# A change to a kernel

A Trainium2 kernel in Tile for eight cores. Each change is traced through the code before it is run; then its result is given, and at the end why.

## The inputs

From the reference program:

~~~python
kernel_name = 'mk_adaln_d1_jaxref_r4_e1bc7a'
_drawn_inputs = setup_float32
def setup_float32(seed: int=0):
    np.random.seed(seed)
    _w = jnp.asarray
    def _L0_attn_setup():
        import jax, jax.numpy as jnp
        import numpy as np
        B, S, HID = (4, 256, 256)
        H, D = (16, 64)
        NEG_INF = -10000000000.0
        def rope_alternate(inputs, position, min_timescale=1.0, max_timescale=10000.0):
            d = inputs.shape[-1]
            half = d // 2
            fraction = 2.0 * jnp.arange(half, dtype=jnp.float32) / d
            timescale = min_timescale * (max_timescale / min_timescale) ** fraction
            sinusoid = position[:, :, None, None] / timescale
            sin, cos = (jnp.sin(sinusoid), jnp.cos(sinusoid))
            first, second = jnp.split(inputs, 2, axis=-1)
            return jnp.concatenate([(first * cos - second * sin).astype(inputs.dtype), (second * cos + first * sin).astype(inputs.dtype)], axis=-1)
        key = jax.random.key(0)
        k1, k2, k3 = jax.random.split(key, 3)
        x = jax.random.normal(k1, (B, S, HID), dtype=jnp.float32)
        wqkv = jax.random.normal(k2, (HID, 3 * H * D), dtype=jnp.float32) * (1.0 / np.sqrt(HID))
        wo = jax.random.normal(k3, (H * D, HID), dtype=jnp.float32) * (1.0 / np.sqrt(H * D))
        return {'x': x, 'wqkv': wqkv, 'wo': wo}
    _L0_attn_in = _L0_attn_setup()
    def _L0_ffn_setup():
        import jax, jax.numpy as jnp
        import numpy as np
        NUM_EXPERTS = 8
        HIDDEN = 256
        FFN = 1024
        BATCH = 2
        SEQ = 512
        key = jax.random.key(0)
        k_x, k_g, k_u, k_d = jax.random.split(key, 4)
        scale_in = 1.0 / np.sqrt(HIDDEN)
        scale_mid = 1.0 / np.sqrt(FFN)
        return {'hidden_states': jax.random.normal(k_x, (BATCH, SEQ, HIDDEN), dtype=jnp.float32), 'Wg': jax.random.normal(k_g, (NUM_EXPERTS, HIDDEN, FFN), dtype=jnp.float32) * scale_in, 'Wu': jax.random.normal(k_u, (NUM_EXPERTS, HIDDEN, FFN), dtype=jnp.float32) * scale_in, 'Wd': jax.random.normal(k_d, (NUM_EXPERTS, FFN, HIDDEN), dtype=jnp.float32) * scale_mid}
    _L0_ffn_in = _L0_ffn_setup()
    _L0_c = _w((lambda *s: np.random.randn(*s).astype(np.float32) * 0.05)(8, 256))
    _L0_wmod = _w((lambda *s: np.random.randn(*s).astype(np.float32) * 0.05)(256, 6 * 256) * 256 ** (-0.5))
    _d = {'L0_attn_x': _L0_attn_in['x'], 'L0_attn_wqkv': _L0_attn_in['wqkv'], 'L0_attn_wo': _L0_attn_in['wo'], 'L0_ffn_Wg': _L0_ffn_in['Wg'], 'L0_ffn_Wu': _L0_ffn_in['Wu'], 'L0_ffn_Wd': _L0_ffn_in['Wd'], 'L0_c': _L0_c, 'L0_wmod': _L0_wmod}
    _x0 = _d['L0_attn_x']
    _d['L0_attn_x'] = jax.random.normal(jax.random.fold_in(jax.random.key(0), 1), (8, 512, 256), dtype=_x0.dtype)
    del _x0
    return _d
def setup_float32(seed=0):
    import zlib
    import numpy as np
    out = dict(_drawn_inputs(seed))
    spreads = {}
    factors = {}
    for name, (base, spread) in spreads.items():
        noise = np.random.default_rng([zlib.crc32(name.encode()), seed]).standard_normal(out[name].shape)
        drawn = base * np.exp(spread * noise) if base else spread * noise
        out[name] = jnp.asarray(drawn.astype(out[name].dtype))
    for name, factor in factors.items():
        out[name] = (out[name] * factor).astype(out[name].dtype)
    return out
def setup_inputs():
    return {k: jnp.asarray(v).astype(jnp.bfloat16) for k, v in setup_float32(0).items()}
~~~

## The kernel

This version passes the check below.

~~~python
import contextlib
import numpy as np
import ml_dtypes
import concourse.bass as bass
import concourse.tile as tile
from concourse import mybir
BF16 = mybir.dt.bfloat16
F32 = mybir.dt.float32
ALU = mybir.AluOpType
ACTF = mybir.ActivationFunctionType
P = 128
S = 512
NB = 4
HID = 256
KC = 2
H = 16
D = 64
FQ = H * D
E = 8
FFN = 1024
FT = FFN // P
EPS = 1e-5
def input_shard_spec():
    b = ("core_a", "core_b", "hbm")
    return {"L0_attn_x": (b, None, None), "L0_c": (b, None)}
def _rope_tables():
    half = D // 2
    fraction = 2.0 * np.arange(half, dtype=np.float64) / D
    timescale = 10000.0**fraction
    ang = np.arange(S, dtype=np.float64)[None, :] / timescale[:, None]
    cos, sin = np.cos(ang), np.sin(ang)
    ct = np.concatenate([cos] * 4, axis=0)
    st = np.concatenate([sin] * 4, axis=0)
    t = np.stack([ct, st, -st], axis=1).reshape(P, 3, 2, S // 2)
    return np.ascontiguousarray(t.transpose(0, 2, 1, 3)).reshape(P, 3 * S).astype(ml_dtypes.bfloat16)
class DstSplit:
    def __init__(self, parts):
        self.parts = parts
    def __getitem__(self, key):
        p, k, cols = key
        n = S // len(self.parts)
        a = cols.start // n
        return self.parts[a][p, k, cols.start - a * n : cols.stop - a * n]
def kernel(tc, ins, outs):
    nc = tc.nc
    x_d, wqkv_d, wo_d = ins["L0_attn_x"], ins["L0_attn_wqkv"], ins["L0_attn_wo"]
    wg_d, wu_d, wd_d = ins["L0_ffn_Wg"], ins["L0_ffn_Wu"], ins["L0_ffn_Wd"]
    c_d, wmod_d = ins["L0_c"], ins["L0_wmod"]
    out = outs[0]
    rope_d = nc.inline_tensor(_rope_tables(), name="rope_tables")
    with contextlib.ExitStack() as stack:
        stack.enter_context(tc.manual_schedule())
        cp = stack.enter_context(tc.sbuf_pool(name="const", bufs=1))
        ps = stack.enter_context(tc.psum_pool(name="ps", bufs=1))
        def bank(tag, shape, dtype, bufs=1):
            return ps.tile(shape, dtype, name=tag, tag=tag, bufs=bufs)
        x_sb = cp.tile([P, NB, HID], BF16, name="x_sb")
        c_sb = cp.tile([P, KC], BF16, name="c_sb")
        wmod_sb = cp.tile([P, KC, 6 * HID], BF16, name="wmod_sb", tag="W6")
        wqkv_sb = cp.tile([P, KC, 3 * FQ], BF16, name="wqkv_sb", tag="W12")
        rope_sb = cp.tile([P, 2, 3, S // 2], BF16, name="rope_sb")
        wo_sb = cp.tile([P, FT, HID], BF16, name="wo_sb")
        def load_x(eng, hb):
            eng.dma_start(out=x_sb[:, 2 * hb : 2 * hb + 2], in_=x_d[0, hb * 256 : (hb + 1) * 256].rearrange("(i p) d -> p i d", p=P))
        def load_wmod(eng, lo, hi):
            eng.dma_start(out=wmod_sb[:, :, lo:hi], in_=wmod_d[:, lo:hi].rearrange("(k p) f -> p k f", p=P))
        def load_wqkv(eng, lo, hi):
            eng.dma_start(out=wqkv_sb[:, :, lo:hi], in_=wqkv_d[:, lo:hi].rearrange("(k p) f -> p k f", p=P))
        def load_rope(a):
            nc.sync.dma_start(out=rope_sb[:, a], in_=rope_d[:, a * 3 * S // 2 : (a + 1) * 3 * S // 2].rearrange("p (t s) -> p t s", t=3))
        load_x(nc.sync, 0)
        nc.scalar.dma_start(out=c_sb[:], in_=c_d[0].rearrange("(k p) -> p k", p=P))
        load_wmod(nc.sync, 0, 512)
        load_wqkv(nc.sync, FQ, FQ + S)
        load_wqkv(nc.sync, 0, S)
        load_rope(0)
        load_wqkv(nc.sync, FQ + S, 2 * FQ)
        load_wqkv(nc.sync, S, FQ)
        load_x(nc.sync, 1)
        load_wqkv(nc.sync, 2 * FQ, 3 * FQ)
        load_wmod(nc.sync, 512, 1536)
        load_rope(1)
        nc.sync.dma_start(out=wo_sb[:], in_=wo_d.rearrange("(k p) f -> p k f", p=P))
        wg_sb = [cp.tile([P, KC, FFN], BF16, name=f"wg{e}") for e in range(E)]
        wu_sb = [cp.tile([P, KC, FFN], BF16, name=f"wu{e}") for e in range(E)]
        wd_sb = [cp.tile([P, FT, HID], BF16, name=f"wd{e}") for e in range(E)]
        def load_expert(e, what):
            dst, src = ((wg_sb, wg_d), (wu_sb, wu_d), (wd_sb, wd_d))[what]
            nc.sync.dma_start(out=dst[e][:], in_=src[e].rearrange("(k p) f -> p k f", p=P))
        for what in range(3):
            load_expert(0, what)
        wsrc = cp.tile([P, S], BF16, name="wsrc", tag="M1")
        keep = lambda n=1: warm_up(n, None)
        nc.vector.memset(wsrc[:], 0.0)
        ident = cp.tile([P, P], BF16, name="ident")
        nc.gpsimd.memset(ident[:], 0.0)
        nc.gpsimd.affine_select(out=ident[:], in_=ident[:], compare_op=ALU.not_equal, fill=1.0, base=0, pattern=[[-1, P]], channel_multiplier=1)
        mask = cp.tile([P, S], BF16, name="mask")
        nc.gpsimd.memset(mask[:], 0.0)
        nc.gpsimd.affine_select(out=mask[:, S - P : S], in_=mask[:, S - P : S], compare_op=ALU.is_ge, fill=-8e10, base=0, pattern=[[-1, P]], channel_multiplier=1)
        mhalf = cp.tile([P, NB], F32, name="mhalf")
        nc.gpsimd.memset(mhalf[:], -0.5)
        wk = stack.enter_context(tc.sbuf_pool(name="work", bufs=2))
        st = cp.tile([P, NB, 6], F32, name="st")
        mv = cp.tile([P, 2, NB, 2], F32, name="mv")
        rs = cp.tile([P, 2, NB], F32, name="rs")
        def layer_norm_T(src, blocks, dstT, which):
            layer_norm_stats(src, blocks, which)
            layer_norm_apply(src, blocks, dstT, which)
        def layer_norm_stats(src, blocks, which):
            b0, b1 = blocks[0], blocks[-1] + 1
            for b in blocks:
                sb = wk.tile([P, 6], F32, name="bst", tag="bst")
                nc.vector.bn_stats(sb[:], src[:, b, :])
                nc.vector.bn_aggr(mv[:, which, b, :], sb[:])
            nc.vector.tensor_scalar(rs[:, which, b0:b1], in0=mv[:, which, b0:b1, 1], scalar1=EPS, scalar2=None, op0=ALU.add)
            nc.gpsimd.tensor_tensor(rs[:, which, b0:b1], in0=rs[:, which, b0:b1], in1=mhalf[:, b0:b1], op=ALU.pow)
        def layer_norm_x(src, b, which, tag="mx"):
            xn = wk.tile([P, HID], BF16, name="xn")
            nc.vector.tensor_scalar(xn[:], in0=src[:, b, :], scalar1=mv[:, which, b, 0:1], scalar2=rs[:, which, b : b + 1], op0=ALU.subtract, op1=ALU.mult)
            tp = bank(tag, [P, KC, P], BF16, 2 if tag in "gu" else 1)
            for k in range(KC):
                nc.tensor.transpose(tp[:, k, :], xn[:, k * P : (k + 1) * P], ident[:])
            return tp
        def layer_norm_affine(tp, b, dstT, which, on_dve=False):
            for k in range(KC):
                if on_dve:
                    nc.vector.tensor_scalar(dstT[:, k, b * P : (b + 1) * P], in0=tp[:, k, :], scalar1=modT[which][:, 2 + k : 3 + k], scalar2=modT[which][:, k : k + 1], op0=ALU.mult, op1=ALU.add)
                    continue
                nc.scalar.activation(dstT[:, k, b * P : (b + 1) * P], tp[:, k, :], ACTF.Identity, scale=modT[which][:, 2 + k : 3 + k], bias=modT[which][:, k : k + 1])
        def layer_norm_apply(src, blocks, dstT, which, tag="mx"):
            for b in blocks:
                layer_norm_affine(layer_norm_x(src, b, which, tag), b, dstT, which)
        HS = S // 2
        qT = [cp.tile([P, H // 4, 2, HS], BF16, name=f"qT{a}") for a in range(2)]
        kT = [cp.tile([P, H // 4, 2, HS], BF16, name=f"kT{a}") for a in range(2)]
        v_sb = [cp.tile([P, H, D + 1], BF16, name=f"v{b}", tag=f"v{b}") for b in range(NB)]
        for b in range(NB):
            nc.gpsimd.memset(v_sb[b][:, :, D : D + 1], 1.0)
        hT = [cp.tile([P, KC, HS], BF16, name=f"hT{a}") for a in range(2)]
        h2T = [cp.tile([P, KC, P], BF16, name=f"h2T{b}") for b in range(NB)]
        x1 = [cp.tile([P, HID], F32, name=f"x1{b}") for b in range(NB)]
        def qk_unit(a, which, tg, dve_add=False, tag="g"):
            dst, base = ((kT[a], FQ), (qT[a], 0))[which]
            A = bank(tag, [P, 2, HS], F32, 2)
            for s_ in range(2):
                c0 = base + (2 * tg + s_) * P
                for k in range(KC):
                    nc.tensor.matmul(A[:, s_, :], lhsT=wperm[:, k, c0 : c0 + P], rhs=hT[a][:, k, :], start=(k == 0), stop=(k == KC - 1))
            a_sb = wk.tile([P, 2, HS], BF16, name="a_sb", tag="hh", bufs=4)
            nc.scalar.copy(a_sb[:], A[:])
            def rope():
                t1 = wk.tile([P, 2, HS], BF16, name="t1", tag="s")
                t2 = wk.tile([P, 2, HS], BF16, name="t2", tag="u_sb")
                nc.vector.tensor_tensor(t1[:], in0=a_sb[:], in1=rope_sb[:, a, 0, :].unsqueeze(1).to_broadcast([P, 2, HS]), op=ALU.mult)
                nc.vector.tensor_tensor(t2[:], in0=a_sb[:], in1=rope_sb[:, a, 1:3, :], op=ALU.mult)
                (nc.vector if dve_add else nc.gpsimd).tensor_tensor(dst[:, tg, :, :], in0=t1[:], in1=t2[:, ::-1, :], op=ALU.add)
            return rope
        def v_unit(b, hh):
            a = b // 2
            vp = bank("g", [P, S], F32, 2)
            for k in range(KC):
                nc.tensor.matmul(vp[:], lhsT=hT[a][:, k, (b % 2) * P : (b % 2 + 1) * P], rhs=wqkv_sb[:, k, 2 * FQ + hh * S : 2 * FQ + (hh + 1) * S], start=(k == 0), stop=(k == KC - 1))
            eng = nc.scalar.copy if b < 2 or (b + hh) % 2 else nc.vector.tensor_copy
            eng(v_sb[b][:, hh * 8 : (hh + 1) * 8, :D], vp[:].rearrange("p (h d) -> p h d", d=D))
        GH = 4
        class Attn:
            def __init__(self, i, wide, late=99):
                self.i, self.W = i, (i + 1) * P
                self.wide, self.late = wide, late
                self.nmax = wk.tile([P, H], F32, name="nmax")
                self.rc = wk.tile([P, H], F32, name="rc")
                self.cx = wk.tile([P, H, D], BF16, name="cx", bufs=1)
                self.lgs, self.mls, self.pTs, self.cps = {}, {}, {}, {}
            def mx(self, shape, dtype):
                return bank("acc" if self.wide and shape[1] == GH else "mx", shape, dtype)
            def lg(self, p):
                i, W = self.i, self.W
                if i == 0 and p in (1, 3):
                    banks = [bank(t, [P, S], F32) for t in ("mx", "acc")]
                elif self.wide and p % 2 and p < self.late:
                    banks = [bank("u", [P, S], F32, 2) for _ in range(2)]
                else:
                    banks = [bank(f"lg{o}", [P, S], F32) for o in range(2)]
                tg, j0 = p // 2, (p % 2) * 2
                for half in range((i + 2) // 2):
                    c0, c1 = half * HS, min(W, (half + 1) * HS)
                    for s_ in range(2):
                        for o in range(2):
                            r0 = (j0 + o) * 32
                            nc.tensor.matmul(banks[o][:, c0:c1], lhsT=qT[i // 2][r0 : r0 + 32, tg, s_, (i % 2) * P : (i % 2 + 1) * P], rhs=kT[half][r0 : r0 + 32, tg, s_, : c1 - c0], start=(s_ == 0), stop=(s_ == 1), tile_position=(r0, 0))
                self.lgs[p] = banks
            def ttr(self, p):
                W = self.W
                if self.wide:
                    pair = wk.tile([P, 2, HS], F32, name="mlp", tag="ml")
                    tiles = [pair[:, o, :] for o in range(2)]
                else:
                    tiles = [wk.tile([P, S], F32, name="ml", tag="ml") for o in range(2)]
                for o, lg in enumerate(self.lgs.pop(p)):
                    h = 2 * p + o
                    nc.vector.tensor_tensor_reduce(out=tiles[o][:, :W], in0=lg[:, :W], in1=mask[:, S - W : S], scale=-0.125, scalar=3.0e38, op0=ALU.add, op1=ALU.min, accum_out=self.nmax[:, h : h + 1])
                    self.mls[h] = tiles[o]
            def ex(self, p):
                i, W = self.i, self.W
                if p % 2 == 0:
                    self.pr = wk.tile([P, GH, W], BF16, name="pr", tag="pr")
                for o in range(2):
                    h = 2 * p + o
                    nc.scalar.activation(self.pr[:, h % GH, :], self.mls.pop(h)[:, :W], ACTF.Exp, scale=-1.0, bias=self.nmax[:, h : h + 1])
                if p % 2:
                    pT = wk.tile([P, GH * (i + 1), P], BF16, name="pT", tag="t" if self.wide and p % 4 == 1 else "pT")
                    nc.sync.dma_start_transpose(pT[:], self.pr[:].rearrange("p g w -> p (g w)"))
                    next_load(self, p)
                    self.pTs[p // 2] = pT
            def pv(self, g, tag=None):
                i, pT = self.i, self.pTs.pop(g)
                cps = bank(tag, [P, GH, D + 1], F32) if tag else self.mx([P, GH, D + 1], F32)
                for j in range(GH):
                    h = g * GH + j
                    for kb in range(i + 1):
                        nc.tensor.matmul(cps[:, j, :], lhsT=pT[:, j * (i + 1) + kb, :], rhs=v_sb[kb][:, h, :], start=(kb == 0), stop=(kb == i))
                self.cps[g] = cps
            def cxn(self, g):
                cps = self.cps.pop(g)
                sl = slice(g * GH, (g + 1) * GH)
                nc.vector.reciprocal(self.rc[:, sl], cps[:, :, D])
                nc.vector.tensor_tensor(self.cx[:, sl, :], in0=cps[:, :, :D], in1=self.rc[:, sl].unsqueeze(2).to_broadcast([P, GH, D]), op=ALU.mult)
            def ctp(self, g):
                cxf = self.cx[:].rearrange("p h d -> p (h d)")
                ctp = self.mx([P, 2, P], BF16)
                if g == 0:
                    self.cxT = wk.tile([P, FT, P], BF16, name="cxT", bufs=1)
                for k in range(2):
                    nc.tensor.transpose(ctp[:, k, :], cxf[:, (2 * g + k) * P : (2 * g + k + 1) * P], ident[:])
                nc.scalar.copy(self.cxT[:, 2 * g : 2 * g + 2], ctp[:])
            def wo(self):
                i = self.i
                wop = bank("u", [P, HID], F32, 2) if self.wide else bank("mx", [P, HID], F32)
                for k in range(FT):
                    nc.tensor.matmul(wop[:], lhsT=self.cxT[:, k, :], rhs=wo_sb[:, k, :], start=(k == 0), stop=(k == FT - 1))
                self.wop = wop
            def res(self):
                i, wop = self.i, self.wop
                nc.vector.tensor_tensor(x1[i][:], in0=wop[:], in1=x_sb[:, i, :], op=ALU.add)
                layer_norm_stats(X1(), [i], 1)
        class X1:
            def __getitem__(self, key):
                return x1[key[1]][:, :]
        LAG = 2
        class Ffn:
            def __init__(self, units):
                self.units = units
                self.hh, self.acc = {}, {}
                self.seen = {}
            def up(self, n):
                blk, e, f = self.units[n]
                g = bank("g", [P, 4, P], F32, 2)
                u = bank("u", [P, 4, P], F32, 2)
                for dstp, w in ((g, wg_sb[e]), (u, wu_sb[e])):
                    for j in range(4):
                        for k in range(KC):
                            nc.tensor.matmul(dstp[:, j, :], lhsT=w[:, k, (f + j) * P : (f + j + 1) * P], rhs=h2T[blk][:, k, :], start=(k == 0), stop=(k == KC - 1))
                self.g, self.u = g, u
                self.t = wk.tile([P, 4, P], F32, name="t")
                nc.scalar.activation(self.t[:], g[:], ACTF.Tanh, scale=0.5)
            def gate(self, n, pool_h):
                s = wk.tile([P, 4, P], BF16, name="s")
                hh = wk.tile([P, 4, P], BF16, name="hh", bufs=4)
                if pool_h:
                    u_sb = wk.tile([P, 4, P], BF16, name="u_sb")
                    nc.scalar.copy(u_sb[:], self.u[:])
                nc.vector.scalar_tensor_tensor(s[:], in0=self.t[:], scalar=1.0, in1=self.g[:], op0=ALU.add, op1=ALU.mult)
                if pool_h:
                    nc.gpsimd.tensor_tensor(hh[:], in0=s[:], in1=u_sb[:], op=ALU.mult)
                else:
                    nc.vector.tensor_tensor(hh[:], in0=s[:], in1=self.u[:], op=ALU.mult)
                self.hh[n] = hh
            def down(self, n):
                if n < 0:
                    return
                blk, e, f = self.units[n]
                hh = self.hh.pop(n)
                a = blk // 2
                first = a not in self.acc
                if first:
                    self.acc[a] = bank(("acc", "lg0")[a], [P, 2, HID], F32)
                self.seen[blk] = self.seen.get(blk, 0) + 1
                for j in range(4):
                    nc.tensor.matmul(self.acc[a][:, blk % 2, :], lhsT=hh[:, j, :], rhs=wd_sb[e][:, f + j, :], start=(first and j == 0), stop=(self.seen[blk] == 2 * E and j == 3), skip_group_check=True)
        mines = {}
        def finish_blocks(acc, blocks, tag, last=False):
            nb = len(blocks)
            a = blocks[0] // 2
            if a not in mines:
                mines[a] = cp.tile([P, 2, HID], BF16, name=f"mine{a}", tag=f"M{a}")
            c0 = blocks[0] % 2
            mine = mines[a][:, c0 : c0 + nb, :]
            for b in blocks:
                tmp = wk.tile([P, HID], F32, name="tmp2", tag="tmp", bufs=1)
                nc.vector.tensor_tensor(tmp[:], in0=acc[:, b % 2, :], in1=gates[:, 1, :], op=ALU.mult)
                nc.vector.tensor_tensor(mines[a][:, b % 2, :], in0=tmp[:], in1=x1[b][:], op=ALU.add)
            every = cp.tile([P, 8, nb * HID], BF16, name=f"every{blocks[0]}", tag=tag)
            with tc.collective(replica_groups=[list(range(8))], shared_outs=[every[:]], sems=1) as cc:
                (recv,) = cc.sems
                inc = cc.remote_dma_broadcast_einops(every[:], mine.rearrange("p b d -> p (b d)"), remote_sem=recv, repeat="R p f -> S p R f")
                cc.wait_inc(recv, inc, acquire=[every[:]])
            r0 = blocks[0] * P
            for q in range(2):
                for b in range(nb):
                    (nc.scalar if last and q else nc.sync).dma_start(out=out[q * 4 : q * 4 + 4, r0 + b * P : r0 + (b + 1) * P].rearrange("r p d -> p r d"), in_=every[:, q * 4 : q * 4 + 4, b * HID : (b + 1) * HID])
        warm = bank("acc", [P, S], F32)
        def warm_up(n, warm=warm):
            warm = warm or bank("g", [P, S], F32, 2)
            for _ in range(n):
                nc.tensor.matmul(warm[:], lhsT=wsrc[:, :P], rhs=wsrc[:], start=True, stop=True)
        warm_up(8)
        layer_norm_stats(x_sb, [0, 1], 0)
        sc = cp.tile([P, KC], BF16, name="sc")
        scb = cp.tile([P, 2, KC, P], BF16, name="scb", tag="M0")
        modT = [cp.tile([P, 4], F32, name=f"modT{j}") for j in range(2)]
        gates = cp.tile([P, 2, HID], F32, name="gates")
        if True:
            th = wk.tile([P, KC], F32, name="th", bufs=1)
            nc.scalar.activation(th[:], c_sb[:], ACTF.Tanh, scale=0.5)
            tw = wk.tile([P, KC], F32, name="tw", bufs=1)
            nc.vector.scalar_tensor_tensor(tw[:], in0=th[:], scalar=1.0, in1=c_sb[:], op0=ALU.add, op1=ALU.mult)
            nc.vector.tensor_scalar(sc[:], in0=tw[:], scalar1=0.5, scalar2=None, op0=ALU.mult)
            lo = wk.tile([P, KC], F32, name="lo", bufs=1)
            nc.vector.scalar_tensor_tensor(lo[:], in0=tw[:], scalar=0.5, in1=sc[:], op0=ALU.mult, op1=ALU.subtract)
            nc.vector.tensor_copy(scb[:, 0], sc[:].unsqueeze(2).to_broadcast([P, KC, P]))
            nc.vector.tensor_copy(scb[:, 1], lo[:].unsqueeze(2).to_broadcast([P, KC, P]))
        def mod_columns(j0, vecs):
            mp = bank("mx", [P, 4], F32)
            for j, vec in enumerate(vecs):
                for hh in range(KC):
                    for k in range(KC):
                        nc.tensor.matmul(mp[:, 2 * j + hh : 2 * j + hh + 1], lhsT=wmod_sb[:, k, vec * HID + hh * P : vec * HID + hh * P + P], rhs=sc[:, k : k + 1], start=(k == 0), stop=(k == KC - 1))
            m = modT[j0 // 4]
            nc.vector.tensor_copy(m[:, 0:2], mp[:, 0:2])
            nc.vector.tensor_scalar(m[:, 2:4], in0=mp[:, 2:4], scalar1=1.0, scalar2=None, op0=ALU.add)
        mod_columns(0, (0, 1))
        warm_up(3)
        tps = [layer_norm_x(x_sb, b, 0, f"lg{b}") for b in range(2)]
        warm_up(4)
        wperm = cp.tile([P, KC, 2 * FQ], BF16, name="wperm", tag="W8")
        def build_wperm(base, hf, eng):
            c0 = base + hf * S
            for k in range(KC):
                src = wqkv_sb[:, k, c0 : c0 + S].rearrange("p (g j s c) -> p s g j c", g=2, j=4, s=2)
                dst = wperm[:, k, c0 : c0 + S].rearrange("p (g s j c) -> p s g j c", g=2, s=2, j=4)
                for s_ in range(2):
                    eng.tensor_copy(dst[:, s_], src[:, s_])
        def gate_mm(j):
            vec = (2, 5)[j]
            gp = bank("g", [P, HID], F32, 2)
            for q in range(2):
                for k in range(KC):
                    nc.tensor.matmul(gp[:], lhsT=scb[:, q, k, :], rhs=wmod_sb[:, k, vec * HID : (vec + 1) * HID], start=(q == 0 and k == 0), stop=(q == 1 and k == KC - 1))
            nc.scalar.copy(gates[:, j, :], gp[:])
        def gate_fix(j):
            g_ = gates[:, j, :]
            sg = wk.tile([P, HID], F32, name="sg", tag="tmp", bufs=1)
            nc.gpsimd.tensor_scalar(sg[:], in0=g_, scalar1=0.0, scalar2=2.0, op0=ALU.is_ge, op1=ALU.mult)
            nc.gpsimd.tensor_scalar(sg[:], in0=sg[:], scalar1=-1.0, scalar2=None, op0=ALU.add)
            nc.gpsimd.tensor_tensor(g_, in0=sg[:], in1=g_, op=ALU.mult)
            nc.gpsimd.tensor_scalar(g_, in0=g_, scalar1=0.25, scalar2=(1.0 if j == 0 else 0.5), op0=ALU.max, op1=ALU.mult)
            nc.gpsimd.tensor_tensor(g_, in0=sg[:], in1=g_, op=ALU.mult)
        def fold_gate():
            for k in range(0, FT, 2):
                w = wo_sb[:, k : k + 2, :]
                nc.gpsimd.tensor_tensor(w, in0=w, in1=gates[:, 0, :].unsqueeze(1).to_broadcast([P, 2, HID]), op=ALU.mult)
        loads = [(e, w) for e in range(1, E) for w in range(3)]
        def slot_load():
            load_expert(*loads.pop(0))
        def next_load(at, p):
            n = (1, 1, 0, 0)[at.i]
            for _ in range(n):
                if loads:
                    load_expert(*loads.pop(0))
        build_wperm(FQ, 0, nc.vector)
        build_wperm(0, 0, nc.gpsimd)
        build_wperm(FQ, 1, nc.gpsimd)
        build_wperm(0, 1, nc.gpsimd)
        for b in range(2):
            layer_norm_affine(tps[b], b, DstSplit(hT), 0, b == 1)
        K, Q = 0, 1
        pend = []
        def unit(a, which, tg, dve_add=False, tag="g"):
            pend.append(qk_unit(a, which, tg, dve_add, tag))
        def flush(n=1):
            for _ in range(n):
                if pend:
                    pend.pop(0)()
        at0, at1 = Attn(0, True), Attn(1, True, 4)
        ats = [(at0, p) for p in range(8)] + [(at1, p) for p in range(8)]
        def lg_idx(n):
            if n < 16:
                ats[n][0].lg(ats[n][1])
        unit(0, K, 0, True)
        unit(0, Q, 0, True, "u")
        flush()
        unit(0, K, 1)
        flush()
        unit(0, Q, 1, False, "u")
        lg_idx(0)
        flush()
        unit(0, K, 2, True)
        lg_idx(1)
        flush()
        unit(0, Q, 2, False, "u")
        at0.ttr(0)
        at0.ex(0)
        flush()
        unit(0, K, 3)
        at0.ttr(1)
        at0.ex(1)
        flush()
        lg_idx(2)
        unit(0, Q, 3, False, "u")
        lg_idx(3)
        at0.ttr(2)
        at0.ex(2)
        flush()
        v_unit(0, 0)
        at0.ttr(3)
        at0.ex(3)
        flush()
        lg_idx(4)
        v_unit(0, 1)
        lg_idx(5)
        seq = {}
        def at_idx(n, *fns):
            seq.setdefault(n, []).extend(fns)
        layer_norm_stats(x_sb, [2, 3], 0)
        gate_mm(0)
        gate_fix(0)
        fold_gate()
        at_idx(4, lambda: at0.pv(0), lambda: v_unit(1, 0))
        at_idx(5, lambda: at0.cxn(0), lambda: mod_columns(4, (3, 4)))
        at_idx(6, lambda: at0.pv(1), lambda: v_unit(1, 1))
        at_idx(7, lambda: at0.cxn(1), lambda: at0.ctp(0), keep)
        at_idx(8, lambda: at0.pv(2), keep)
        at_idx(9, lambda: at0.cxn(2), lambda: at0.ctp(1), keep)
        at_idx(10, lambda: at0.pv(3), lambda: at0.ctp(2), keep)
        at_idx(11, lambda: at0.cxn(3), lambda: at0.ctp(3), keep)
        at_idx(12, lambda: at0.wo(), lambda: layer_norm_apply(x_sb, [2], DstSplit(hT), 0, "g"), keep)
        at_idx(13, lambda: at0.res(), lambda: layer_norm_apply(X1(), [0], DstSplit(h2T), 1))
        NIDX = 14
        for n in range(4, NIDX):
            at, p = ats[n]
            at.ttr(p)
            if n + 2 < NIDX:
                lg_idx(n + 2)
            at.ex(p)
            for fn in seq.get(n, []):
                fn()
        at0.wide = at1.wide = False
        at2, at3 = Attn(2, False), Attn(3, False)
        FS = [0, 4]
        units = [(0, e, f) for e in range(6) for f in FS] + [(1, e, f) for e in range(6) for f in FS]
        units += [(b, e, f) for e in (6, 7) for b in (0, 1) for f in FS]
        units += [(b, e, f) for b in (2, 3) for e in range(E) for f in FS]
        ffn = Ffn(units)
        NP = len(units)
        front, back = {}, {}
        def at_slot(d, n, *fns):
            d.setdefault(n, []).extend(fns)
        def pair(at, p, n):
            at_slot(back, n, lambda: (at.lg(p), at.ttr(p)))
            at_slot(front, n + 1, lambda: at.ex(p))
        def fin(at, g, n):
            at_slot(back, n, lambda: (at.pv(g), at.cxn(g)))
            at_slot(back, n + 1, lambda: at.ctp(g))
        def close(at, i, n):
            at_slot(back, n, lambda: (at.wo(), at.res()))
            at_slot(back, n + 2, lambda: layer_norm_apply(X1(), [i], DstSplit(h2T), 1))
        def qk(which, tg, n):
            at_slot(back, n, lambda: (unit(1, which, tg, False, "gu"[which]), flush()))
        for n in range(13):
            at_slot(front, n, slot_load)
        pair(at1, 6, 0)
        pair(at1, 7, 1)
        fin(at1, 0, 0)
        fin(at1, 1, 2)
        fin(at1, 2, 4)
        fin(at1, 3, 6)
        close(at1, 1, 8)
        at_slot(back, 0, lambda: layer_norm_apply(x_sb, [3], DstSplit(hT), 0))
        qk(K, 0, 2)
        qk(Q, 0, 3)
        qk(K, 1, 5)
        qk(Q, 1, 7)
        qk(K, 2, 9)
        qk(Q, 2, 11)
        qk(K, 3, 13)
        qk(Q, 3, 15)
        for n, (b, hh) in zip((4, 6, 20, 22), ((2, 0), (2, 1), (3, 0), (3, 1))):
            at_slot(back, n, lambda b=b, hh=hh: v_unit(b, hh))
        s2 = [8, 9, 10, 11, 13, 14, 16, 17]
        s3 = [19, 21, 23, 24, 26, 27, 29, 30]
        for at, sl in ((at2, s2), (at3, s3)):
            for p in range(8):
                pair(at, p, sl[p])
                if p % 2:
                    fin(at, p // 2, sl[p] + 4)
            close(at, at.i, sl[7] + 6)
        at_slot(back, 33, lambda: gate_mm(1), lambda: gate_fix(1))
        at_slot(back, 42, lambda: finish_blocks(ffn.acc[0], [0, 1], "W12"))
        at_slot(back, 51, lambda: finish_blocks(ffn.acc[1], [2], "W8"))
        for n in range(NP):
            ffn.up(n)
            for fn in front.get(n, []):
                fn()
            ffn.gate(n, n < 36 and n % 4 != 3)
            ffn.down(n - LAG)
            for fn in back.get(n, []):
                fn()
        for n in range(NP - LAG, NP):
            ffn.down(n)
        finish_blocks(ffn.acc[1], [3], "W6", True)
~~~

## The check

Each version is built for the chip and then run in the instruction-level simulator with its race detector on. The run must end, and the outputs must be finite and agree with the reference within bounds. A version can fail by a data race, a semaphore race, a deadlock, NaN or inf, wrong values, a read of memory that it has not written, or a refusal by the build. The simulator fills memory that was never written with NaN and refuses most reads of bytes that still belong to an earlier tile. Tile gives a tile its slot at its first write; tiles of one tag take their slots in the order in which the code first writes them, while other ready work may be reordered; a deadlock over slots is found when the kernel is built.

## Change 1, to the kernel above

~~~diff
--- before.py
+++ after.py
@@ -115,13 +115,17 @@
                 nc.vector.bn_aggr(mv[:, which, b, :], sb[:])
             nc.vector.tensor_scalar(rs[:, which, b0:b1], in0=mv[:, which, b0:b1, 1], scalar1=EPS, scalar2=None, op0=ALU.add)
             nc.gpsimd.tensor_tensor(rs[:, which, b0:b1], in0=rs[:, which, b0:b1], in1=mhalf[:, b0:b1], op=ALU.pow)
-        def layer_norm_x(src, b, which, tag="mx"):
+        def layer_norm_xn(src, b, which):
             xn = wk.tile([P, HID], BF16, name="xn")
             nc.vector.tensor_scalar(xn[:], in0=src[:, b, :], scalar1=mv[:, which, b, 0:1], scalar2=rs[:, which, b : b + 1], op0=ALU.subtract, op1=ALU.mult)
+            return xn
+        def layer_norm_tr(xn, tag="mx"):
             tp = bank(tag, [P, KC, P], BF16, 2 if tag in "gu" else 1)
             for k in range(KC):
                 nc.tensor.transpose(tp[:, k, :], xn[:, k * P : (k + 1) * P], ident[:])
             return tp
+        def layer_norm_x(src, b, which, tag="mx"):
+            return layer_norm_tr(layer_norm_xn(src, b, which), tag)
         def layer_norm_affine(tp, b, dstT, which, on_dve=False):
             for k in range(KC):
                 if on_dve:
@@ -148,21 +152,25 @@
                 for k in range(KC):
                     nc.tensor.matmul(A[:, s_, :], lhsT=wperm[:, k, c0 : c0 + P], rhs=hT[a][:, k, :], start=(k == 0), stop=(k == KC - 1))
             a_sb = wk.tile([P, 2, HS], BF16, name="a_sb", tag="hh", bufs=4)
-            nc.scalar.copy(a_sb[:], A[:])
+            def evac():
+                nc.scalar.copy(a_sb[:], A[:])
             def rope():
                 t1 = wk.tile([P, 2, HS], BF16, name="t1", tag="s")
                 t2 = wk.tile([P, 2, HS], BF16, name="t2", tag="u_sb")
                 nc.vector.tensor_tensor(t1[:], in0=a_sb[:], in1=rope_sb[:, a, 0, :].unsqueeze(1).to_broadcast([P, 2, HS]), op=ALU.mult)
                 nc.vector.tensor_tensor(t2[:], in0=a_sb[:], in1=rope_sb[:, a, 1:3, :], op=ALU.mult)
                 (nc.vector if dve_add else nc.gpsimd).tensor_tensor(dst[:, tg, :, :], in0=t1[:], in1=t2[:, ::-1, :], op=ALU.add)
-            return rope
-        def v_unit(b, hh):
+            return evac, rope
+        def v_unit(b, hh, later=False, tag="g"):
             a = b // 2
-            vp = bank("g", [P, S], F32, 2)
+            vp = bank(tag, [P, S], F32, 2)
             for k in range(KC):
                 nc.tensor.matmul(vp[:], lhsT=hT[a][:, k, (b % 2) * P : (b % 2 + 1) * P], rhs=wqkv_sb[:, k, 2 * FQ + hh * S : 2 * FQ + (hh + 1) * S], start=(k == 0), stop=(k == KC - 1))
-            eng = nc.scalar.copy if b < 2 or (b + hh) % 2 else nc.vector.tensor_copy
-            eng(v_sb[b][:, hh * 8 : (hh + 1) * 8, :D], vp[:].rearrange("p (h d) -> p h d", d=D))
+            def evac(eng=nc.scalar.copy):
+                eng(v_sb[b][:, hh * 8 : (hh + 1) * 8, :D], vp[:].rearrange("p (h d) -> p h d", d=D))
+            if later:
+                return evac
+            evac()
         GH = 4
         class Attn:
             def __init__(self, i, wide, late=99):
@@ -171,7 +179,7 @@
                 self.nmax = wk.tile([P, H], F32, name="nmax")
                 self.rc = wk.tile([P, H], F32, name="rc")
                 self.cx = wk.tile([P, H, D], BF16, name="cx", bufs=1)
-                self.lgs, self.mls, self.pTs, self.cps = {}, {}, {}, {}
+                self.lgs, self.mls, self.pTs, self.cps, self.ctps = {}, {}, {}, {}, {}
             def mx(self, shape, dtype):
                 return bank("acc" if self.wide and shape[1] == GH else "mx", shape, dtype)
             def lg(self, p):
@@ -209,7 +217,7 @@
                     h = 2 * p + o
                     nc.scalar.activation(self.pr[:, h % GH, :], self.mls.pop(h)[:, :W], ACTF.Exp, scale=-1.0, bias=self.nmax[:, h : h + 1])
                 if p % 2:
-                    pT = wk.tile([P, GH * (i + 1), P], BF16, name="pT", tag="t" if self.wide and p % 4 == 1 else "pT")
+                    pT = wk.tile([P, GH * (i + 1), P], BF16, name="pT", tag="t" if self.i == 0 and p % 4 == 1 else "pT")
                     nc.sync.dma_start_transpose(pT[:], self.pr[:].rearrange("p g w -> p (g w)"))
                     next_load(self, p)
                     self.pTs[p // 2] = pT
@@ -233,13 +241,14 @@
                     self.cxT = wk.tile([P, FT, P], BF16, name="cxT", bufs=1)
                 for k in range(2):
                     nc.tensor.transpose(ctp[:, k, :], cxf[:, (2 * g + k) * P : (2 * g + k + 1) * P], ident[:])
-                nc.scalar.copy(self.cxT[:, 2 * g : 2 * g + 2], ctp[:])
-            def wo(self):
-                i = self.i
-                wop = bank("u", [P, HID], F32, 2) if self.wide else bank("mx", [P, HID], F32)
-                for k in range(FT):
-                    nc.tensor.matmul(wop[:], lhsT=self.cxT[:, k, :], rhs=wo_sb[:, k, :], start=(k == 0), stop=(k == FT - 1))
-                self.wop = wop
+                self.ctps[g] = ctp
+            def cte(self, g):
+                nc.scalar.copy(self.cxT[:, 2 * g : 2 * g + 2], self.ctps.pop(g)[:])
+            def wo(self, lo=0, hi=FT):
+                if lo == 0:
+                    self.wop = bank("u", [P, HID], F32, 2) if self.wide else bank("mx", [P, HID], F32)
+                for k in range(lo, hi):
+                    nc.tensor.matmul(self.wop[:], lhsT=self.cxT[:, k, :], rhs=wo_sb[:, k, :], start=(k == 0), stop=(k == FT - 1))
             def res(self):
                 i, wop = self.i, self.wop
                 nc.vector.tensor_tensor(x1[i][:], in0=wop[:], in1=x_sb[:, i, :], op=ALU.add)
@@ -387,7 +396,9 @@
         K, Q = 0, 1
         pend = []
         def unit(a, which, tg, dve_add=False, tag="g"):
-            pend.append(qk_unit(a, which, tg, dve_add, tag))
+            evac, rope = qk_unit(a, which, tg, dve_add, tag)
+            evac()
+            pend.append(rope)
         def flush(n=1):
             for _ in range(n):
                 if pend:
@@ -436,16 +447,17 @@
         gate_mm(0)
         gate_fix(0)
         fold_gate()
+        ln0 = {}
         at_idx(4, lambda: at0.pv(0), lambda: v_unit(1, 0))
         at_idx(5, lambda: at0.cxn(0), lambda: mod_columns(4, (3, 4)))
         at_idx(6, lambda: at0.pv(1), lambda: v_unit(1, 1))
-        at_idx(7, lambda: at0.cxn(1), lambda: at0.ctp(0), keep)
-        at_idx(8, lambda: at0.pv(2), keep)
-        at_idx(9, lambda: at0.cxn(2), lambda: at0.ctp(1), keep)
-        at_idx(10, lambda: at0.pv(3), lambda: at0.ctp(2), keep)
-        at_idx(11, lambda: at0.cxn(3), lambda: at0.ctp(3), keep)
-        at_idx(12, lambda: at0.wo(), lambda: layer_norm_apply(x_sb, [2], DstSplit(hT), 0, "g"), keep)
-        at_idx(13, lambda: at0.res(), lambda: layer_norm_apply(X1(), [0], DstSplit(h2T), 1))
+        at_idx(7, lambda: at0.cxn(1), lambda: at0.ctp(0), lambda: at0.cte(0), keep)
+        at_idx(8, lambda: at0.pv(2), lambda: layer_norm_apply(x_sb, [2], DstSplit(hT), 0, "g"), keep)
+        at_idx(9, lambda: at0.cxn(2), lambda: at0.ctp(1), lambda: at0.cte(1), keep)
+        at_idx(10, lambda: at0.pv(3), lambda: at0.ctp(2), lambda: at0.cte(2), lambda: layer_norm_apply(x_sb, [3], DstSplit(hT), 0, "g"))
+        at_idx(11, lambda: at0.cxn(3), lambda: at0.wo(0, 6), lambda: at0.ctp(3), lambda: at0.cte(3), lambda: unit(1, K, 0))
+        at_idx(12, lambda: at0.wo(6), lambda: at0.res(), lambda: at1.pv(0), lambda: unit(1, Q, 0))
+        at_idx(13, lambda: at1.cxn(0), lambda: ln0.update(tp=layer_norm_x(X1(), 0, 1)), flush, lambda: layer_norm_affine(ln0["tp"], 0, DstSplit(h2T), 1), lambda: at1.pv(1), lambda: v_unit(2, 0))
         NIDX = 14
         for n in range(4, NIDX):
             at, p = ats[n]
@@ -463,59 +475,90 @@
         units += [(b, e, f) for b in (2, 3) for e in range(E) for f in FS]
         ffn = Ffn(units)
         NP = len(units)
-        front, back = {}, {}
+        frontA, frontD, back = {}, {}, {}
         def at_slot(d, n, *fns):
             d.setdefault(n, []).extend(fns)
         def pair(at, p, n):
             at_slot(back, n, lambda: (at.lg(p), at.ttr(p)))
-            at_slot(front, n + 1, lambda: at.ex(p))
+            at_slot(frontA, n + 1, lambda: at.ex(p))
+        mx_used = set()
+        def mx_slot(n):
+            while n in mx_used:
+                n += 1
+            mx_used.add(n)
+            return n
         def fin(at, g, n):
-            at_slot(back, n, lambda: (at.pv(g), at.cxn(g)))
-            at_slot(back, n + 1, lambda: at.ctp(g))
+            n = mx_slot(n)
+            at_slot(back, n, lambda: at.pv(g))
+            return fin2(at, g, n + 1)
+        def fin2(at, g, n):
+            at_slot(frontD, n, lambda: at.cxn(g))
+            n = mx_slot(n)
+            at_slot(back, n, lambda: at.ctp(g))
+            at_slot(frontA, n + 1, lambda: at.cte(g))
+            return n + 1
+        def ln_stage(i, n):
+            st_ = {}
+            n = mx_slot(n)
+            at_slot(frontD, n, lambda: st_.update(xn=layer_norm_xn(X1(), i, 1)))
+            at_slot(back, n, lambda: st_.update(tp=layer_norm_tr(st_["xn"])))
+            at_slot(frontA, n + 1, lambda: layer_norm_affine(st_["tp"], i, DstSplit(h2T), 1))
         def close(at, i, n):
-            at_slot(back, n, lambda: (at.wo(), at.res()))
-            at_slot(back, n + 2, lambda: layer_norm_apply(X1(), [i], DstSplit(h2T), 1))
+            n = mx_slot(n)
+            at_slot(back, n, at.wo)
+            at_slot(frontD, n + 1, at.res)
+            ln_stage(i, n + 2)
         def qk(which, tg, n):
-            at_slot(back, n, lambda: (unit(1, which, tg, False, "gu"[which]), flush()))
+            d = {}
+            at_slot(back, n, lambda: d.update(f=qk_unit(1, which, tg, False, "gu"[which])))
+            at_slot(frontA, n + 1, lambda: d["f"][0]())
+            at_slot(frontD, n + 2, lambda: d["f"][1]())
+        def vu(b, hh, n):
+            d = {}
+            at_slot(back, n, lambda: d.update(f=v_unit(b, hh, True, "gu"[hh])))
+            at_slot(frontA, n + 1, lambda: d["f"]())
         for n in range(13):
-            at_slot(front, n, slot_load)
+            at_slot(frontA, n, slot_load)
+        at_slot(frontD, 0, lambda: at1.cxn(1), flush)
         pair(at1, 6, 0)
         pair(at1, 7, 1)
-        fin(at1, 0, 0)
-        fin(at1, 1, 2)
-        fin(at1, 2, 4)
-        fin(at1, 3, 6)
-        close(at1, 1, 8)
-        at_slot(back, 0, lambda: layer_norm_apply(x_sb, [3], DstSplit(hT), 0))
-        qk(K, 0, 2)
-        qk(Q, 0, 3)
-        qk(K, 1, 5)
-        qk(Q, 1, 7)
-        qk(K, 2, 9)
-        qk(Q, 2, 11)
-        qk(K, 3, 13)
-        qk(Q, 3, 15)
-        for n, (b, hh) in zip((4, 6, 20, 22), ((2, 0), (2, 1), (3, 0), (3, 1))):
-            at_slot(back, n, lambda b=b, hh=hh: v_unit(b, hh))
-        s2 = [8, 9, 10, 11, 13, 14, 16, 17]
-        s3 = [19, 21, 23, 24, 26, 27, 29, 30]
+        for g in range(2):
+            n = mx_slot(1)
+            at_slot(back, n, lambda g=g: at1.ctp(g))
+            at_slot(frontA, n + 1, lambda g=g: at1.cte(g))
+        fin(at1, 2, 3)
+        close(at1, 1, fin(at1, 3, 5))
+        qk(K, 1, 2)
+        qk(Q, 1, 4)
+        vu(2, 1, 6)
+        s2 = [5, 7, 8, 10, 12, 13, 15, 16]
+        s3 = [18, 19, 21, 22, 24, 25, 27, 28]
+        qk(K, 2, 6)
+        qk(Q, 2, 8)
+        qk(K, 3, 10)
+        qk(Q, 3, 11)
+        vu(3, 0, 14)
+        vu(3, 1, 17)
         for at, sl in ((at2, s2), (at3, s3)):
             for p in range(8):
                 pair(at, p, sl[p])
-                if p % 2:
-                    fin(at, p // 2, sl[p] + 4)
-            close(at, at.i, sl[7] + 6)
+            for g in range(4):
+                n = fin(at, g, max(sl[2 * g + 1] + 4, 9 if at is at2 else 0))
+            close(at, at.i, n)
         at_slot(back, 33, lambda: gate_mm(1), lambda: gate_fix(1))
         at_slot(back, 42, lambda: finish_blocks(ffn.acc[0], [0, 1], "W12"))
         at_slot(back, 51, lambda: finish_blocks(ffn.acc[1], [2], "W8"))
         for n in range(NP):
             ffn.up(n)
-            for fn in front.get(n, []):
+            for fn in frontA.pop(n, []):
+                fn()
+            for fn in frontD.pop(n, []):
                 fn()
             ffn.gate(n, n < 36 and n % 4 != 3)
             ffn.down(n - LAG)
-            for fn in back.get(n, []):
+            for fn in back.pop(n, []):
                 fn()
+        assert not frontA and not frontD and not back
         for n in range(NP - LAG, NP):
             ffn.down(n)
         finish_blocks(ffn.acc[1], [3], "W6", True)
~~~

### Trace

1. The diff, in order.
- `layer_norm_x` is split into `layer_norm_xn` (DVE, tag `xn`) and `layer_norm_tr` (PE, PSUM).
- `qk_unit` returns `evac, rope`, and `a_sb` (tag `hh`, 4 slots) is written in `evac`.
- `v_unit` gains `later` and `tag`.
- `ctps` is added, and `ctp` is split into `ctp` and `cte`.
- at1's `pT` always takes tag `pT`.
- `wo` takes `lo, hi`.
- `unit` calls `evac()` and queues `rope`.
- The `at_idx` entries for n=7..13 are rewritten.
- `front` becomes `frontA` and `frontD`. `mx_slot`, `fin2`, `ln_stage` and `vu` are new, and the slot lists and tails change.

2. Helper splits. `layer_norm_x` still composes the same two halves with the same operands. Both early uses get their order back through `evac(); pend.append(rope)`. The start sequence has eight units and eight `flush` calls, so `pend` is empty at n=4. No tag grows: at1's `pT` is 8·128·2 = 2048 bytes, and tag `pT` already holds at3's 4096.

3. n=8..11: does `unit(1, K, 0)` read a whole `hT[1]`? Block 2 is written at n=8 (columns 256..384, a=1, local 0..128) and block 3 at n=10 (local 128..256). Both evacuate on ACT before the unit at n=11. The statistics `layer_norm_stats(x_sb, [2, 3], 0)` precede the loop, so nothing is unwritten.

4. The split `wo`. At n=11 `wo(0, 6)` reads `cxT` chunks 0..5, which `cte(0)`, `cte(1)` and `cte(2)` wrote at n=7, 9 and 10. Chunks 6 and 7 come from `cte(3)` later at n=11 and are read at n=12 by `wo(6)`. `lo == 0` allocates once, `start` is at k=0 and `stop` at k=7. Does another group clear the `wop` bank in between? `wop` has a `u` bank to itself, and the Trainium skill's PSUM page confines a clear to one bank. Both `u` slots were held by `at1.lg(3)`, issued at n=9. `at1.ttr(3)` reads them at the head of n=11. at1 p=5 fails `p < self.late` (4), so it goes to `lg0`/`lg1`. The slot is free.

5. The `acc` bank in order: `pv(2)` n=8, `cxn(2)` n=9, `pv(3)` n=10, `cxn(3)` n=11, `at1.pv(0)` n=12, `at1.cxn(0)` n=13, `at1.pv(1)` n=13, `at1.cxn(1)` frontD 0. The next writer is `ffn.acc[0]` in `down(0)` at slot 2. `at1.wide` is still true at 12 and 13, so `mx()` gives `acc` there. Each reader comes before the next writer.

6. `cx` and `cxT` have one slot each. `at1.cxn(0)` (n=13) follows `at0.ctp(3)` (n=11). at1's `cxT` is first written by `cte(0)` at frontA 2, after `at0.wo(6)` at n=12. The rest depends on the slot numbers.

7. `mx_slot` by hand.
- at1: ctp(0) 1, ctp(1) 2; pv(2) 3, ctp 4, cte 5; pv(3) 5, ctp 6, cte 7; wo 7, res 8, LN 9, affine 10.
- at2, `s2`: pv 11/14/17/20, ctp 12/15/18/21, cte 13/16/19/22; wo 22, res 23, LN 24, affine 25.
- at3: pv(0) 23, with cxn at 24. Slot 24 is taken, so ctp(0) is 25 and cte 26. Then pv 26, ctp 27; pv 29, ctp 30; pv 32, ctp 33, cte 34; wo 34, res 35, LN 36, affine 37.

Each `mx` slot has one PE write in `back`, and its reader is in front n+1, before the next `back`. `mx` at n=13 (`ln0`) is released by its affine before slot 1. `cx`: at1's last ctp 6 against at2's cxn 12, and 21 against 24. `cxT`: wo 7 against cte 13, and wo 22 against cte 26. No inversion.

8. Can a held `g` or `u` bank deadlock? ACT runs tanh(n+1) before the evacuation at frontA n+1. A cycle would need `up(n+1)` to wait on that evacuation. `up(n)` holds slot A, `qk` at n takes B, and `up(n+1)` takes A, released by `gate(n)`. B is needed only by `up(n+2)`, after the evacuation. Two held banks of one tag in the same slot would close the cycle. The placements are g: 2, 6, 10, 14 and u: 4, 6, 8, 11, 17. Slot 6 holds K2 on `g` and `vu(2, 1)` on `u`, which are different tags. `gate_mm(1)` at 33 evacuates at once. No cycle.

9. The `hh` tag. The tightest spot is slot 12: K3's `a_sb` (frontA 11 to frontD 12) and Q3's (frontA 12 to frontD 13). At frontA 12 the live tiles are hh10, hh11 and K3; Q3 makes four. Then `rope` of K3 at frontD 12 frees one before `gate(12)` writes hh12. Where a rotation gave hh12 the slot of hh10, it would await `down(10)`, which PE reaches without `gate(12)`. Slot 7 has hh5, hh6, K2 and hh7, which is four. It fits.

10. `pT`, two slots. at0 g3 goes at `pv(3)` n=10, before at1 ex(3) n=11; at1 g0 at n=12, before ex(5) n=13; g1 at n=13, before ex(7) frontA 2. at2 writes at 8, 11, 14, 17 after pv 3, 5, 11, 14. at3 writes at 20, 23, 26, 29 after 17, 20, 23, 26. All releases precede. `ml` for neighbours 7 and 8: ex(frontA 8) precedes ttr(back 8).

11. Reads before writes. at2's lg(0) is at 5, and tg0's ropes are at n=13 and frontD 0. tg1's ropes are at 4 and 6 against lg(2) at 8. tg2's are at 8 and 10 against lg(4) at 12. tg3's are at 12 and 13 against lg(6) at 15. at3 is later. `v_sb[2]`: n=13 and frontA 7 against pv 11. `v_sb[3]`: 15 and 18 against pv 23. `h2T[1]` affine 10 against unit 12; `h2T[2]` 25 against 32; `h2T[3]` 37 against 48.

12. Remaining places. `loads` has 21 entries: thirteen `slot_load` plus eight from at0 and at1, so no pop from an empty list. The last lg is at 28, before `lg0` becomes `acc[1]` at slot 34. `wperm` is last read at 11, `wqkv` at 17 and `wmod` at 33; their tags are reused at 51, 42 and the end. NP = 64 and every key is below it, so the assertion holds. The new operands run on DVE, ACT and PE, none on GpSimd from PSUM.

13. Weighing. No fault was found. The riskiest access is Q3's `a_sb` in a full `hh` tag at slot 12, closed by `at_slot(frontD, n + 2, lambda: d["f"][1]())`, which frees K3's before `ffn.gate`. Next is the held `g`/`u` banks, closed by the distinct placements. The forecast is a pass, the residual doubt being a slot cycle overlooked in the build.

Verdict before the run: it passes the check (chance of passing: 89 in 100).

### Result

The version passed the check.

## Why change 1 passed

A near version deadlocked:

~~~text
concourse.bass_interp.DeadlockException: Deadlock detected!
Tile mx_2006 (needed by I-2007, InstMatmult from kernel.py::125) is waiting for a slot of tag 'mx' (without tag= or offset=, a tile's tag is its name) of pool 'ps' (bufs=1); all of that tag's slots are held by mx_2002.
If the tiles on a line above must be live at the same time, raise bufs= for their tag or give some of them another tag.
Core 0, ins I-2008, InstMatmult from kernel.py::125 deadlocked waiting for instruction I-2007, InstMatmult from kernel.py::125 to start in instruction I-2008
[cut]
~~~

From that version to this one (the hunks that bear on the fault; one other is left out):

~~~diff
--- before.py
+++ after.py
@@ -482,17 +482,28 @@
             at_slot(back, n, lambda: (at.lg(p), at.ttr(p)))
             at_slot(frontA, n + 1, lambda: at.ex(p))
+        mx_used = set()
+        def mx_slot(n):
+            while n in mx_used:
+                n += 1
+            mx_used.add(n)
+            return n
         def fin(at, g, n):
+            n = mx_slot(n)
             at_slot(back, n, lambda: at.pv(g))
-            fin2(at, g, n + 1)
+            return fin2(at, g, n + 1)
         def fin2(at, g, n):
             at_slot(frontD, n, lambda: at.cxn(g))
+            n = mx_slot(n)
             at_slot(back, n, lambda: at.ctp(g))
             at_slot(frontA, n + 1, lambda: at.cte(g))
+            return n + 1
         def ln_stage(i, n):
             st_ = {}
+            n = mx_slot(n)
             at_slot(frontD, n, lambda: st_.update(xn=layer_norm_xn(X1(), i, 1)))
             at_slot(back, n, lambda: st_.update(tp=layer_norm_tr(st_["xn"])))
             at_slot(frontA, n + 1, lambda: layer_norm_affine(st_["tp"], i, DstSplit(h2T), 1))
         def close(at, i, n):
+            n = mx_slot(n)
             at_slot(back, n, at.wo)
             at_slot(frontD, n + 1, at.res)
@@ -530,12 +540,10 @@
         vu(3, 0, 14)
         vu(3, 1, 17)
-        fs2 = [11, 13, 17, 20]
         for at, sl in ((at2, s2), (at3, s3)):
             for p in range(8):
                 pair(at, p, sl[p])
             for g in range(4):
-                fin(at, g, fs2[g] if at is at2 else sl[2 * g + 1] + 4)
-        close(at2, 2, 22)
-        close(at3, 3, sl[7] + 7)
+                n = fin(at, g, max(sl[2 * g + 1] + 4, 9 if at is at2 else 0))
+            close(at, at.i, n)
         at_slot(back, 33, lambda: gate_mm(1), lambda: gate_fix(1))
         at_slot(back, 42, lambda: finish_blocks(ffn.acc[0], [0, 1], "W12"))
~~~

The easiest place to break is tag `mx`, which has one slot. A transpose tile written in `back` at slot n is read only in the front of n+1, so two such writes in one slot cannot both hold it.

The near version put two at slot 24. `sl[2 * g + 1] + 4` gives at3's first `pv` 19 + 4 = 23, so its `ctp(0)` lands at 24. `close(at2, 2, 22)` puts `layer_norm_tr` at 22 + 2 = 24, registered after it. Counting from the first hunk header of change 1, kernel.py::125 is the transpose in `layer_norm_tr`; I-2007 and I-2008 are likely its two transposes, and `mx_2002` likely the `ctp(0)` tile. Its reader `at.cte(g)` comes at `frontA` 25, behind the tanh of `up(25)`, whose matmuls stand behind the waiting transposes. The message states the single slot and its holder; the code, with each engine kept in written order by `tc.manual_schedule()`, gives the cycle.

Here `while n in mx_used:` keeps the slots distinct. With `close` inside the loop, at2's norm takes 24 first and `ctp(0)` moves to 25, after the norm's affine at `frontA` 25. Returning `n + 1` carries a shift on to `close`. The build found the deadlock, so no near program reached a chip.

The trace in hindsight. The forecast was right. Step 7 decided it: it ran `mx_slot` by hand and found the very collision of the near version, "Slot 24 is taken, so ctp(0) is 25 and cte 26." Recounting gives the same slots: at2's `wo` 22 and norm 24; at3's `pv` 23, 26, 29, 32, `ctp` 25, 27, 30, 33, `wo` 34 and norm 36. Step 13 ranked the `hh` tag and the held `g`/`u` banks as riskiest, while the near run shows `mx` at slot 24 was the place that had broken. The pass settles the residual doubt about a slot cycle in the build. No step rested on left-out lines.

To carry over. When a one-slot PSUM tile is written at the end of one pipeline step and read in the next, list every writer of that tag per step across all the streams that overlap, and check that no step has two.
